# Start-up of the pairwise field-product kernel: split input loads, regrouped first transposes and projections, and a first output piece stored in two halves

A Trainium2 kernel in raw Bass, reviewed for correctness before it was run.

## The reference

~~~python
import numpy as np
import jax
import jax.numpy as jnp
def _softmax(x, axis=-1):
    return jax.nn.softmax(x, axis=axis)
def _gelu(x):
    return jax.nn.gelu(x, approximate=True)
def _silu(x):
    return jax.nn.silu(x)
def _sigmoid(x):
    return jax.nn.sigmoid(x)
def _layernorm(x, axis=-1, eps=1e-05):
    m = jnp.mean(x, axis=axis, keepdims=True)
    v = jnp.var(x, axis=axis, keepdims=True)
    return (x - m) / jnp.sqrt(v + eps)
def _scatter_add(tgt, idx, src, axis=0):
    return tgt.at[idx].add(src)
def _segment_sum(src, seg, n):
    return jax.ops.segment_sum(src, seg, n)
kernel_name = 'mk_rec_standalone_d1_rec_r8_d40e78'
def setup_inputs(seed: int=0):
    np.random.seed(seed)
    _w = jnp.asarray
    def _rec_inputs():
        import jax
        import jax.numpy as jnp
        _rk = jax.random.key(seed)
        r_inputs = -0.000612844 + 1.00049 * jax.random.normal(jax.random.fold_in(_rk, 1), (512, 50, 32), jnp.float32)
        return r_inputs
    r_inputs = _rec_inputs()
    def _L0_rec_setup():
        import jax, jax.numpy as jnp
        import numpy as np
        key = jax.random.key(seed)
        k1, k2 = jax.random.split(key)
        B, F, E = (256, 50, 32)
        inputs = jax.random.normal(k1, (B, F, E), dtype=jnp.float32)
        limit = np.sqrt(6.0 / (E + E)).astype(np.float32)
        bilinear_kernel = jax.random.uniform(k2, (F, E, E), dtype=jnp.float32, minval=-limit, maxval=limit)
        return {'inputs': inputs, 'bilinear_kernel': bilinear_kernel, 'field_size': F, 'embedding_size': E}
    _L0_rec_all = _L0_rec_setup()
    _L0_rec_in = {k: v for k, v in _L0_rec_all.items() if k in ('bilinear_kernel',)}
    del _L0_rec_all
    return {'r_inputs': r_inputs, 'L0_rec_bilinear_kernel': _L0_rec_in['bilinear_kernel']}
def reference(r_inputs, L0_rec_bilinear_kernel):
    import jax
    import jax.numpy as jnp
    def _L0_rec_ref(inputs, bilinear_kernel, field_size, embedding_size):
        import jax, jax.numpy as jnp
        import numpy as np
        x = jnp.reshape(inputs, (-1, field_size, embedding_size))
        proj = jnp.einsum('bfe,feg->bfg', x, bilinear_kernel)
        out = proj[:, :, None, :] * x[:, None, :, :]
        B = x.shape[0]
        return out.reshape(B, field_size * field_size, embedding_size)
    y = _L0_rec_ref(r_inputs, L0_rec_bilinear_kernel, 50, 32)
    return y
_drawn_inputs = setup_inputs
def setup_inputs(seed=0):
    import zlib
    import numpy as np
    out = dict(_drawn_inputs(seed))
    spreads = {}
    factors = {}
    for name, (base, spread) in spreads.items():
        noise = np.random.default_rng([zlib.crc32(name.encode()), seed]).standard_normal(out[name].shape)
        drawn = base * np.exp(spread * noise) if base else spread * noise
        out[name] = jnp.asarray(drawn.astype(out[name].dtype))
    for name, factor in factors.items():
        out[name] = (out[name] * factor).astype(out[name].dtype)
    return out
~~~

## The kernel before

This version passed the check below.

~~~python
import concourse.bass as bass
from concourse import mybir
from contextlib import ExitStack
P = 128
def field_products_kernel(nc: bass.Bass, x: bass.AP, w: bass.AP, out: bass.AP):
    fp32 = mybir.dt.float32
    ALU = mybir.AluOpType
    B, F, E = x.shape
    TILES = B // P
    ROW = F * E
    PAIRS = F // 2
    K = 2 * E
    RING = 5
    BLOCKS = PAIRS // RING
    BCOLS = RING * K
    PIECE = 2 * ROW
    assert TILES * P == B and PAIRS * 2 == F and BLOCKS * RING == PAIRS
    x_rows = x.rearrange("(t p) f e -> p t (f e)", p=P)
    w_rows = w.rearrange("f e g -> e f g")
    out_rows = out.rearrange("(t p) (c q) e -> t p c (q e)", p=P, c=PAIRS)
    with ExitStack() as ctx:
        def sb(name, shape):
            return ctx.enter_context(nc.sbuf_tensor(name, shape, fp32))
        def ps(name, shape):
            return ctx.enter_context(nc.psum_tensor(name, shape, fp32))
        def sem(name):
            return ctx.enter_context(nc.semaphore(name))
        x_sb = sb("x_sb", [P, TILES * ROW])
        proj_sb = sb("proj_sb", [P, TILES * ROW])
        w_sb = sb("w_sb", [E, ROW])
        ident = sb("ident", [P, P])
        x_block = sb("x_block", [P, BCOLS])
        xT = sb("xT", [E, 2 * RING * P])
        ring = [sb(f"ring{s}", [P, PIECE]) for s in range(RING)]
        xT_ps = ps("xT_ps", [E, 3 * 512])
        proj_ps = ps("proj_ps", [P, 512])
        x0_loaded = sem("x0_loaded")
        x_loaded = sem("x_loaded")
        w_loaded = sem("w_loaded")
        ident_zero = sem("ident_zero")
        ident_ready = sem("ident_ready")
        block_copied = sem("block_copied")
        transposed = sem("transposed")
        xT_ready = sem("xT_ready")
        projected = sem("projected")
        proj_ready = sem("proj_ready")
        filled = sem("filled")
        stored = [sem(f"stored{s}") for s in range(RING)]
        FIRST_LOTS = [(0, 1), (1, RING)]
        def tiles_and_blocks(eng, first, block):
            first()
            with eng.Fori(1, BLOCKS) as k:
                block(0, k, k)
            with eng.Fori(1, TILES) as t:
                with eng.Fori(0, BLOCKS) as k:
                    block(t, k, t * BLOCKS + k)
        with nc.Block() as block:
            @block.sync
            def _(sp):
                sp.dma_start(x_sb[:, 0:ROW], x_rows[:, 0, :]).then_inc(x0_loaded, 16)
                sp.dma_start(x_sb[:, ROW:TILES * ROW].rearrange("p (t c) -> p t c", c=ROW),
                             x_rows[:, 1:TILES, :]).then_inc(x_loaded, 16)
                def store(t, k, u):
                    for s in range(RING):
                        sp.wait_ge(filled, u * RING + s + 1)
                        sp.dma_start(out_rows[bass.ds(t, 1), :, bass.ds(k * RING + s, 1), :],
                                     ring[s][:, :]).then_inc(stored[s], 16)
                tiles_and_blocks(sp, lambda: store(0, 0, 0), store)
                for s in range(RING):
                    sp.wait_ge(stored[s], 16 * TILES * BLOCKS)
            @block.gpsimd
            def _(pool):
                nc.gpsimd.memset(ident[:, :], 0.0).then_inc(ident_zero, 1)
                pool.wait_ge(ident_zero, 1)
                nc.gpsimd.affine_select(out=ident[:, :], in_=ident[:, :], compare_op=ALU.not_equal, fill=1.0,
                                        base=0, pattern=[[-1, P]], channel_multiplier=1).then_inc(ident_ready, 1)
            @block.vector
            def _(dve):
                def multiply(x_col, proj_col, s):
                    x_in = x_sb[:, bass.ds(x_col, ROW)].rearrange("p (a c) -> p a c", a=1)
                    proj_in = proj_sb[:, bass.ds(proj_col, K)].rearrange("p (i a g) -> p i a g", i=2, a=1)
                    nc.vector.tensor_tensor(
                        out=ring[s][:, :].rearrange("p (i j e) -> p i j e", i=2, e=E),
                        in0=x_in.rearrange("p a (j e) -> p a j e", e=E).to_broadcast([P, 2, F, E]),
                        in1=proj_in.to_broadcast([P, 2, F, E]),
                        op=ALU.mult).then_inc(filled, 1)
                def first():
                    dve.wait_ge(x0_loaded, 16)
                    for lot, (a, b) in enumerate(FIRST_LOTS):
                        dve.wait_ge(proj_ready, lot + 1)
                        for s in range(a, b):
                            multiply(0, s * K, s)
                def products(t, k, u):
                    dve.wait_ge(proj_ready, u + 2)
                    for s in range(RING):
                        dve.wait_ge(stored[s], u * 16)
                        multiply(t * ROW, u * BCOLS + s * K, s)
                first()
                with dve.Fori(1, BLOCKS) as k:
                    products(0, k, k)
                dve.wait_ge(x_loaded, 16)
                with dve.Fori(1, TILES) as t:
                    with dve.Fori(0, BLOCKS) as k:
                        products(t, k, t * BLOCKS + k)
            @block.scalar
            def _(act):
                act.dma_start(w_sb[:, :].rearrange("e (f g) -> e f g", g=E), w_rows).then_inc(w_loaded, 16)
                def evacuate(lot, a, b, col):
                    act.wait_ge(transposed, lot + 1)
                    nc.scalar.copy(xT[:, 2 * a * P:2 * b * P],
                                   xT_ps[:, 2 * a * P:2 * b * P]).then_inc(xT_ready, 1)
                    act.wait_ge(projected, lot + 1)
                    nc.scalar.copy(proj_sb[:, bass.ds(col, (b - a) * K)],
                                   proj_ps[:, a * K:b * K]).then_inc(proj_ready, 1)
                def first():
                    for lot, (a, b) in enumerate(FIRST_LOTS):
                        evacuate(lot, a, b, a * K)
                def project(t, k, u):
                    nc.scalar.copy(x_block[:, :], x_sb[:, bass.ds(u * BCOLS, BCOLS)]).then_inc(block_copied, 1)
                    evacuate(u + 1, 0, RING, u * BCOLS)
                first()
                with act.Fori(1, BLOCKS) as k:
                    project(0, k, k)
                act.wait_ge(x_loaded, 16)
                with act.Fori(1, TILES) as t:
                    with act.Fori(0, BLOCKS) as k:
                        project(t, k, t * BLOCKS + k)
            @block.tensor
            def _(pe):
                def project(lot, a, b, src, w_col):
                    for f in range(2 * a, 2 * b):
                        last = nc.tensor.transpose(xT_ps[:, f * P:(f + 1) * P], src[:, f * E:(f + 1) * E],
                                                   ident[:, :])
                    last.then_inc(transposed, 1)
                    pe.wait_ge(xT_ready, lot + 1)
                    if not isinstance(lot, int) or lot > 0:
                        pe.wait_ge(proj_ready, lot)
                    for f in range(2 * a, 2 * b):
                        last = nc.tensor.matmul(proj_ps[:, f * E:(f + 1) * E], xT[:, f * P:(f + 1) * P],
                                                w_sb[:, bass.ds(w_col + (f - 2 * a) * E, E)],
                                                start=True, stop=True)
                    last.then_inc(projected, 1)
                pe.wait_ge(ident_ready, 1)
                pe.wait_ge(x0_loaded, 16)
                pe.wait_ge(w_loaded, 16)
                for lot, (a, b) in enumerate(FIRST_LOTS):
                    project(lot, a, b, x_sb, a * K)
                def block_step(t, k, u):
                    pe.wait_ge(block_copied, u)
                    project(u + 1, 0, RING, x_block, k * BCOLS)
                tiles_and_blocks(pe, lambda: None, block_step)
_INS = ['r_inputs', 'L0_rec_bilinear_kernel']
def kernel(**inputs):
    import numpy as _np
    import concourse.bacc as _bacc
    from concourse import mybir as _mybir
    from concourse.bass_utils import run_bass_kernel_spmd as _run
    nc = _bacc.Bacc("TRN2", target_bir_lowering=False, num_devices=1)
    arrays, args = {}, []
    for name in _INS:
        a = _np.ascontiguousarray(inputs[name])
        arrays[f"in_{name}_dram"] = a
        args.append(nc.dram_tensor(f"in_{name}_dram", a.shape, _mybir.dt.from_np(a.dtype), kind="ExternalInput").ap())
    b, f, e = inputs['r_inputs'].shape
    out = nc.dram_tensor("out_0_dram", (b, f * f, e), _mybir.dt.float32, kind="ExternalOutput").ap()
    field_products_kernel(nc, *args, out)
    r = _run(nc, [arrays], core_ids=[0])
    return r.results[0]["out_0_dram"]
~~~

## The change

The change shortens the time until the first output store leaves the core. The first tile of x and the weights are each loaded as a small head, covering the first ten fields, and a remainder, so that TensorE can start on the head alone. TensorE runs all the first-block transposes before it needs any weights, with the second lot in its own PSUM banks so that ScalarE can evacuate the first lot meanwhile. The first output piece is computed and stored as two one-field halves; steady-state blocks work as before.

~~~diff
--- before.py
+++ after.py
@@ -33,10 +33,12 @@
         xT = sb("xT", [E, 2 * RING * P])
         ring = [sb(f"ring{s}", [P, PIECE]) for s in range(RING)]
         xT_ps = ps("xT_ps", [E, 3 * 512])
         proj_ps = ps("proj_ps", [P, 512])
-        x0_loaded = sem("x0_loaded")
+        x_head_loaded = sem("x_head_loaded")
+        x_tile_loaded = sem("x_tile_loaded")
         x_loaded = sem("x_loaded")
+        w_head_loaded = sem("w_head_loaded")
         w_loaded = sem("w_loaded")
         ident_zero = sem("ident_zero")
         ident_ready = sem("ident_ready")
         block_copied = sem("block_copied")
@@ -44,10 +46,13 @@
         xT_ready = sem("xT_ready")
         projected = sem("projected")
         proj_ready = sem("proj_ready")
         filled = sem("filled")
+        half_filled = sem("half_filled")
+        half_stored = sem("half_stored")
         stored = [sem(f"stored{s}") for s in range(RING)]
         FIRST_LOTS = [(0, 1), (1, RING)]
+        FIRST_AT = [0, 512]
         def tiles_and_blocks(eng, first, block):
             first()
             with eng.Fori(1, BLOCKS) as k:
                 block(0, k, k)
@@ -56,17 +61,28 @@
                     block(t, k, t * BLOCKS + k)
         with nc.Block() as block:
             @block.sync
             def _(sp):
-                sp.dma_start(x_sb[:, 0:ROW], x_rows[:, 0, :]).then_inc(x0_loaded, 16)
+                sp.dma_start(x_sb[:, 0:BCOLS], x_rows[:, 0, 0:BCOLS]).then_inc(x_head_loaded, 16)
+                sp.dma_start(x_sb[:, BCOLS:ROW], x_rows[:, 0, BCOLS:ROW]).then_inc(x_tile_loaded, 16)
                 sp.dma_start(x_sb[:, ROW:TILES * ROW].rearrange("p (t c) -> p t c", c=ROW),
                              x_rows[:, 1:TILES, :]).then_inc(x_loaded, 16)
                 def store(t, k, u):
                     for s in range(RING):
                         sp.wait_ge(filled, u * RING + s + 1)
                         sp.dma_start(out_rows[bass.ds(t, 1), :, bass.ds(k * RING + s, 1), :],
                                      ring[s][:, :]).then_inc(stored[s], 16)
-                tiles_and_blocks(sp, lambda: store(0, 0, 0), store)
+                def first():
+                    half = PIECE // 2
+                    sp.wait_ge(half_filled, 1)
+                    sp.dma_start(out_rows[0, :, 0, 0:half], ring[0][:, 0:half]).then_inc(half_stored, 16)
+                    sp.wait_ge(filled, 1)
+                    sp.dma_start(out_rows[0, :, 0, half:PIECE], ring[0][:, half:PIECE]).then_inc(stored[0], 16)
+                    for s in range(1, RING):
+                        sp.wait_ge(filled, s + 1)
+                        sp.dma_start(out_rows[0, :, s, :], ring[s][:, :]).then_inc(stored[s], 16)
+                tiles_and_blocks(sp, first, store)
+                sp.wait_ge(half_stored, 16)
                 for s in range(RING):
                     sp.wait_ge(stored[s], 16 * TILES * BLOCKS)
             @block.gpsimd
             def _(pool):
@@ -75,27 +91,32 @@
                 nc.gpsimd.affine_select(out=ident[:, :], in_=ident[:, :], compare_op=ALU.not_equal, fill=1.0,
                                         base=0, pattern=[[-1, P]], channel_multiplier=1).then_inc(ident_ready, 1)
             @block.vector
             def _(dve):
-                def multiply(x_col, proj_col, s):
-                    x_in = x_sb[:, bass.ds(x_col, ROW)].rearrange("p (a c) -> p a c", a=1)
-                    proj_in = proj_sb[:, bass.ds(proj_col, K)].rearrange("p (i a g) -> p i a g", i=2, a=1)
-                    nc.vector.tensor_tensor(
-                        out=ring[s][:, :].rearrange("p (i j e) -> p i j e", i=2, e=E),
-                        in0=x_in.rearrange("p a (j e) -> p a j e", e=E).to_broadcast([P, 2, F, E]),
-                        in1=proj_in.to_broadcast([P, 2, F, E]),
-                        op=ALU.mult).then_inc(filled, 1)
+                def multiply(x_col, proj_col, buffer, fields):
+                    return nc.vector.tensor_tensor(
+                        out=buffer.rearrange("p (i j e) -> p i j e", i=fields, e=E),
+                        in0=x_sb[:, bass.ds(x_col, ROW)].rearrange("p (a j e) -> p a j e", a=1, e=E)
+                        .to_broadcast([P, fields, F, E]),
+                        in1=proj_sb[:, bass.ds(proj_col, fields * E)].rearrange("p (i a g) -> p i a g", a=1, g=E)
+                        .to_broadcast([P, fields, F, E]),
+                        op=ALU.mult)
                 def first():
-                    dve.wait_ge(x0_loaded, 16)
-                    for lot, (a, b) in enumerate(FIRST_LOTS):
-                        dve.wait_ge(proj_ready, lot + 1)
-                        for s in range(a, b):
-                            multiply(0, s * K, s)
+                    half = PIECE // 2
+                    dve.wait_ge(x_head_loaded, 16)
+                    dve.wait_ge(x_tile_loaded, 16)
+                    dve.wait_ge(proj_ready, 1)
+                    multiply(0, 0, ring[0][:, 0:half], 1).then_inc(half_filled, 1)
+                    multiply(0, E, ring[0][:, half:PIECE], 1).then_inc(filled, 1)
+                    dve.wait_ge(proj_ready, 2)
+                    for s in range(1, RING):
+                        multiply(0, s * K, ring[s][:, :], 2).then_inc(filled, 1)
+                    dve.wait_ge(half_stored, 16)
                 def products(t, k, u):
                     dve.wait_ge(proj_ready, u + 2)
                     for s in range(RING):
                         dve.wait_ge(stored[s], u * 16)
-                        multiply(t * ROW, u * BCOLS + s * K, s)
+                        multiply(t * ROW, u * BCOLS + s * K, ring[s][:, :], 2).then_inc(filled, 1)
                 first()
                 with dve.Fori(1, BLOCKS) as k:
                     products(0, k, k)
                 dve.wait_ge(x_loaded, 16)
@@ -103,36 +124,40 @@
                     with dve.Fori(0, BLOCKS) as k:
                         products(t, k, t * BLOCKS + k)
             @block.scalar
             def _(act):
-                act.dma_start(w_sb[:, :].rearrange("e (f g) -> e f g", g=E), w_rows).then_inc(w_loaded, 16)
-                def evacuate(lot, a, b, col):
+                w_fields = w_sb[:, :].rearrange("e (f g) -> e f g", g=E)
+                act.dma_start(w_fields[:, 0:2 * RING, :], w_rows[:, 0:2 * RING, :]).then_inc(w_head_loaded, 16)
+                act.dma_start(w_fields[:, 2 * RING:F, :], w_rows[:, 2 * RING:F, :]).then_inc(w_loaded, 16)
+                def evacuate(lot, a, b, col, at=0):
                     act.wait_ge(transposed, lot + 1)
                     nc.scalar.copy(xT[:, 2 * a * P:2 * b * P],
-                                   xT_ps[:, 2 * a * P:2 * b * P]).then_inc(xT_ready, 1)
+                                   xT_ps[:, at:at + 2 * (b - a) * P]).then_inc(xT_ready, 1)
                     act.wait_ge(projected, lot + 1)
                     nc.scalar.copy(proj_sb[:, bass.ds(col, (b - a) * K)],
                                    proj_ps[:, a * K:b * K]).then_inc(proj_ready, 1)
                 def first():
                     for lot, (a, b) in enumerate(FIRST_LOTS):
-                        evacuate(lot, a, b, a * K)
+                        evacuate(lot, a, b, a * K, FIRST_AT[lot])
                 def project(t, k, u):
                     nc.scalar.copy(x_block[:, :], x_sb[:, bass.ds(u * BCOLS, BCOLS)]).then_inc(block_copied, 1)
                     evacuate(u + 1, 0, RING, u * BCOLS)
                 first()
+                act.wait_ge(x_tile_loaded, 16)
                 with act.Fori(1, BLOCKS) as k:
                     project(0, k, k)
                 act.wait_ge(x_loaded, 16)
                 with act.Fori(1, TILES) as t:
                     with act.Fori(0, BLOCKS) as k:
                         project(t, k, t * BLOCKS + k)
             @block.tensor
             def _(pe):
-                def project(lot, a, b, src, w_col):
-                    for f in range(2 * a, 2 * b):
-                        last = nc.tensor.transpose(xT_ps[:, f * P:(f + 1) * P], src[:, f * E:(f + 1) * E],
-                                                   ident[:, :])
+                def transpose(a, b, src, at=0):
+                    for i, f in enumerate(range(2 * a, 2 * b)):
+                        last = nc.tensor.transpose(xT_ps[:, at + i * P:at + (i + 1) * P],
+                                                   src[:, f * E:(f + 1) * E], ident[:, :])
                     last.then_inc(transposed, 1)
+                def project(lot, a, b, w_col):
                     pe.wait_ge(xT_ready, lot + 1)
                     if not isinstance(lot, int) or lot > 0:
                         pe.wait_ge(proj_ready, lot)
                     for f in range(2 * a, 2 * b):
@@ -140,15 +165,19 @@
                                                 w_sb[:, bass.ds(w_col + (f - 2 * a) * E, E)],
                                                 start=True, stop=True)
                     last.then_inc(projected, 1)
                 pe.wait_ge(ident_ready, 1)
-                pe.wait_ge(x0_loaded, 16)
+                pe.wait_ge(x_head_loaded, 16)
+                for lot, (a, b) in enumerate(FIRST_LOTS):
+                    transpose(a, b, x_sb, FIRST_AT[lot])
+                pe.wait_ge(w_head_loaded, 16)
+                for lot, (a, b) in enumerate(FIRST_LOTS):
+                    project(lot, a, b, a * K)
                 pe.wait_ge(w_loaded, 16)
-                for lot, (a, b) in enumerate(FIRST_LOTS):
-                    project(lot, a, b, x_sb, a * K)
                 def block_step(t, k, u):
                     pe.wait_ge(block_copied, u)
-                    project(u + 1, 0, RING, x_block, k * BCOLS)
+                    transpose(0, RING, x_block)
+                    project(u + 1, 0, RING, k * BCOLS)
                 tiles_and_blocks(pe, lambda: None, block_step)
 _INS = ['r_inputs', 'L0_rec_bilinear_kernel']
 def kernel(**inputs):
     import numpy as _np
~~~

## The check

The check is the build for the chip, then a run in the instruction-level simulator with its race detector on. The run must end, and the outputs must be finite and agree with the reference within bounds. The ways it can end:

A. it passes
B. a data race: two accesses to the same memory (SBUF, PSUM or DRAM) that nothing orders, a PSUM bank conflict among them
C. a semaphore race: a wait that different increments can meet, or an increment or clear that is not ordered with a wait and can change what the wait sees
D. deadlock or hang: instructions wait on each other for ever, whether the build finds the cycle, the simulator stops, or the run times out
E. NaN or inf turns up in an output or on the way
F. wrong values: finite, but they differ from the reference by more than the check allows
G. a read of memory that was never written or still holds another tile's data, or an access out of bounds
H. the build refuses the kernel: no space, an operand or instruction that the hardware rules do not allow, or a check of the builder such as low-precision accumulation
I. the chip stops the program with an error

## The review, before the run

Constants: TILES=4, ROW=1600, K=64, RING=5, BLOCKS=5, BCOLS=320, PIECE=3200, half=1600.

**PSUM `xT_ps` (three banks).** This is the riskiest area, because PE now issues lot 1's transposes without waiting for ScalarE to read lot 0.
- Lot 0 writes columns 0:256, which is bank 0. With `FIRST_AT = [0, 512]`, lot 1 writes 512:1536, which is banks 1 and 2. ScalarE's lot 0 copy reads `xT_ps[:, 0:256]`, bank 0 only, so the overlap shares no bank.
- Each 128-column transpose stays inside one bank. `[E, 1536]` fp32 is exactly three banks, so `proj_ps` stays in a bank of its own.
- The lot 1 copy waits for `transposed` 2 and reads 512:1536, all of it written. It lands in `xT[:, 256:1280]`, where the matmuls for f=2..9 look.
- Block 1 rewrites columns 0:1280 after `pe.wait_ge(block_copied, u)`. That increment follows both ScalarE evacuations, so no reader remains. `evacuate(u + 1, 0, RING, ...)` uses `at=0` and reads the same 1280 columns.

**`proj_ps`.** Lot 1's matmuls still wait for `proj_ready` 1, so they never write the bank while ScalarE reads lot 0. Block u waits for `proj_ready` u+1. Every matmul is its own group with `start=True, stop=True`, so no accumulation is at risk.

**`xT` and `x_block`.** ScalarE overwrites `xT` only after waiting for the previous lot's `projected`. It rewrites `x_block` only after the previous block's `transposed` and `projected`. Both orders are unchanged.

**`x_sb`.** There are three DMAs into disjoint columns, each with its own semaphore.
- PE's first transposes read fields 0..9, columns 0:320, behind `x_head_loaded`.
- DVE reads all 1600 columns after both `x_head_loaded` and `x_tile_loaded`.
- ScalarE used to inherit the load through PE. It now has `act.wait_ge(x_tile_loaded, 16)` before reading columns 320:1600 for u=1..4. Later tiles stay behind `x_loaded`.

**`w_sb`.** The head covers fields 0..9. The two first lots reach at most column 64 + 7·32 + 32 = 320. `pe.wait_ge(w_loaded, 16)` stands before any k ≥ 1 block.

**`ring[0]`.** DVE writes 0:1600 and signals `half_filled`, then writes 1600:3200 and signals `filled`. SP stores each half after its own signal, on separate semaphores. Before ring[0] is reused at u=1, DVE has passed `dve.wait_ge(half_stored, 16)` and then `stored[0]` ≥ 16, so both reads have finished. This is the place that deserves the least trust.

**Counts.**
- `filled`: 1 + 4 = 5 in the start, so `u * RING + s + 1` still fits at u=1, up to 100 at the end.
- `stored[s]`: 1 + 4 + 15 = 20 stores, 320 = 16·TILES·BLOCKS. `half_stored` reaches 16 and SP waits for it at the end.
- `transposed`, `xT_ready`, `projected` and `proj_ready`: two from the start, then u+2 for block u, matching every wait. Each has one producer engine in order.
- Each ring semaphore has at most one store in flight, so partial DMA increments cannot mix.

**Deadlock.** PE lot 0 projection needs `xT_ready` 1, which needs only `transposed` 1. ScalarE then needs `projected` 1, which needs only `w_head_loaded`. PE's lot 1 needs `proj_ready` 1, which comes before ScalarE's next wait. DVE's `half_stored` wait depends on SP, which at that point needs only signals already given. No cycle exists.

**Shapes and values.** For `fields=1` the output is [128,1,50,32], x is the same shape, and proj is [128,1,1,32] broadcast over j. `fields=2` gives the former views. Half 0 uses proj columns 0:32 (i=0) and half 1 uses 32:64 (i=1), matching `out_rows[0, :, 0, 0:half]` and its complement. The two DRAM ranges are disjoint. Both DVE inputs start at partition 0. Arithmetic is unchanged.

Chances: A 94%, B 2%, C 1%, D 0.5%, E 0.5%, F 0.5%, G 0.5%, H 0.7%, I 0.3%.

Forecast: A.

## The result

The version passed the check.

## Why

The steady-state loops keep the ordering of the earlier version, which passed. The risk lies in the start and in the hand-over to block 1. The pass shows that the whole arrangement meets this check in the simulator. No run with a part left out is shown, so each slip below is reasoned from the code and not run.

**First transposes without a wait between lots.** PE now issues lot 1's transposes before it waits for `xT_ready`. ScalarE may be reading lot 0 at that moment. `FIRST_AT = [0, 512]` keeps them apart: lot 0 fills columns 0:256 of bank 0, and lot 1 fills 512:1536, which is banks 1 and 2. The old placement was `f * P`, which starts lot 1 at column 256, in bank 0. It was safe earlier because PE waited for `xT_ready` first. Kept with the new order, it would let PE write the bank that ScalarE reads. The Trainium skill, page "PSUM — Partial Sum Buffer", counts that as a collision even at disjoint columns.

**Reuse of `xT_ps` in block 1.** PE passes `pe.wait_ge(xT_ready, lot + 1)` with the value 2 before lot 1's matmuls. Both ScalarE reads have therefore finished before block 1's transposes write columns 0:1280.

**The two halves of `ring[0]`.** The first half's store raises `half_stored`, and the second half's raises `stored[0]`. At u=1 DVE overwrites all 3200 columns, and `stored[s]` ≥ 16 covers the second half. `dve.wait_ge(half_stored, 16)` covers the first. Without it, the second store's completion would have to imply the first's, which needs the later store to use every DMA engine that the earlier one uses. The Trainium skill, page "DMA: Bandwidth & Descriptors", says completion is not first-in, first-out per issuing engine.

Putting both halves on `stored[0]` would be wrong. Two stores in flight would share a semaphore, a wait for 16 could be met by a mixture of their increments, and the final count would be 336 where the code expects 320.

**The split x load.** PE needs only columns 0:320 for ten fields, behind `x_head_loaded`. ScalarE first reads `x_sb` at u=1, columns 320:640. Its own `act.wait_ge(x_tile_loaded, 16)` orders that read. PE's start no longer implies the remainder, and DVE's wait on it signals nothing that ScalarE waits for. Dropping the line would leave the copy racing the load.

**The split weight load.** Lot 1's last slice ends at 64 + 7·32 + 32 = 320, the end of the head. `pe.wait_ge(w_loaded, 16)` stands before the loops, whose first slice starts at 320.

**Counts.** The start gives two increments each of `transposed`, `xT_ready`, `projected` and `proj_ready`. Block u then adds number u+2, which is what the waits for its data ask for; PE's wait before it rewrites `proj_ps` asks for `proj_ready` u+1, the previous block's. `filled` receives 1 + 4 = 5 from the start, because the first half goes to `half_filled`. Had both halves raised `filled` with the later waits left as they are, every later store could have started one piece early.

The evidence does not settle whether the start became shorter, since no timing is shown.

## On a chip

No chip run is shown. The separation of the early transposes from ScalarE's read matters most on the chip, where the Trainium skill, page "PSUM — Partial Sum Buffer", says a same-bank, same-quadrant overlap raises an error and returns wrong data. By the code, the two use different banks and the other reuses examined stand behind semaphores, so nothing shown points to a failure there.

## The review in hindsight

The forecast was right. The deciding step was working out bank numbers for the early transposes: "Lot 0 writes columns 0:256, which is bank 0", against 512:1536 for lot 1. The second was tracing `ring[0]` to its reuse at u=1 and finding that both `half_stored` and `stored[0]` stand before it.

One argument can be made more direct. For the rewrite of `xT_ps` in block 1, the review relied on `pe.wait_ge(block_copied, u)` and on the claim that "That increment follows both ScalarE evacuations". For the reads of `xT_ps` the claim is right: between them and that increment ScalarE waits for `projected` 2, which PE raises after its own wait for `xT_ready` 2. The direct proof is PE's own wait for `xT_ready` 2 before lot 1's matmuls, because the two increments sit on the very copies that read the banks. The conclusion is the same.

## What to carry to other kernels

When a load is split, list every engine that reads the buffer and find its own wait for the part it reads, since an order once inherited through another engine may cover only the head. When a store is split, check that reuse of the buffer waits for every part, and that the older counters still receive the number of increments their waits expect. When an engine is allowed to run ahead in PSUM, compare bank numbers as well as column ranges.
